# A change to a kernel

A Trainium2 kernel in raw Bass. Each change is traced through the code before it is run; then its result is given, and at the end why.

## The inputs

From the reference program:

~~~python
kernel_name = 'mk_audio_tower_d1_tok_audfeat2048_r4_778e33'
~~~

The reference program's inputs, by name, type and shape:

~~~text
x: float32 [64, 125, 64]
L0_tok_W: float32 [1024, 512]
L0_tok_b: float32 [512]
L0_tok_g1: float32 [1024]
L0_tok_b1: float32 [1024]
L0_tok_g2: float32 [512]
L0_tok_b2: float32 [512]
L0_attn_w_gate: float32 [2816, 512]
L0_attn_g_gate: float32 [512]
L0_attn_w_down: float32 [512, 1408]
L0_attn_g_down: float32 [1408]
L0_ffn_router_w: float32 [32, 512]
L0_ffn_w_gate: float32 [32, 512, 192]
L0_ffn_w_up: float32 [32, 512, 192]
L0_ffn_w_down: float32 [32, 192, 512]
~~~

## The kernel

This version passes the check below. Parts that the changes do not touch are left out, as marked.

~~~python
import concourse.bass as bass
from concourse import mybir
from contextlib import ExitStack
F32 = mybir.dt.float32
F32R = mybir.dt.float32r
BF16 = mybir.dt.bfloat16
F16 = mybir.dt.float16
I32 = mybir.dt.int32
ALU = mybir.AluOpType
ACT = mybir.ActivationFunctionType
AX = mybir.AxisListType
NB, NPATCH, TIN, FEAT = 64, 7, 16, 64
TOK = NB * NPATCH
NG, G = 4, TOK // 4
KIN = TIN * FEAT
KC = KIN // 128
D = 512
# ... lines 18 to 20 left out
NE, TOPK, IE = 32, 8, 192
P = 128
LIST = 32
LEAD = 4
FAR = 6
NL = 96
ROW = D + NE
ROWS = P + TOK
IB = IE - P
WG = 2 * 4 * IE
WCOLS = WG + 2 * D
MAGIC = 1.5 * 2.0 ** 23
QUANT_MAGIC = MAGIC + 0x3E00
R = 12
NLIST = 8
EPS6, EPS5 = 1e-6, 1e-5
UNPICKED = 1024.0
N_ROOTS = 6 * NG
def sought_early(t):
    return Tile(2 * t + 3) if t in (1, 2) else None
def sought_in(t):
    n = 2 * t + LEAD if t < FAR - LEAD else t + FAR
    return Tile(n) if n < NE else Quad(0, n - NE) if n < NE + 2 else None
def wait(eng, sem, value):
    if isinstance(value, int) and value <= 0:
        return
    eng.wait_ge(sem, value)
class Tile:
    def __init__(self, t):
        self.t, self.slot, self.two, self.four, self.eight = t, t % R, t % 2, t % 4, t % 8
    def upto(self, d=0):
        return self.t + d + 1
# ... lines 53 to 59 stand in the diff
    def __init__(self, k, i):
        self.k, self.i, self.two, self.eight = k, i, i, i
    def upto(self, d=0):
        return 2 * self.k + (NE + self.i + d + 1)
    def first_list(self):
        return NLIST * self.k + 4 * self.i
    def lists(self, u):
        return R * self.k + (NE + 4 * self.i + u + 1)
    def slot_of(self, u):
        return (NE + 4 * self.i + u) % R
    def loaded(self, u):
        return 16 * self.k + 16 * ((NE + 4 * self.i + u) // R + 1)
# ... lines 72 to 78 stand in the diff
    with eng.Fori(0, n_pairs) as k:
        yield k, n_pairs
def program(nc, x, w_tok, vecs, gb1, w_in, w_down, g_down, w_router, ffn, out):
    rows_dram = nc.dram_tensor("token_rows", (ROWS, ROW), F32).ap()
    acc_dram = [nc.dram_tensor(f"sum{n}", (ROWS, D), F32).ap() for n in range(2)]
    ctx = ExitStack()
    with ctx:
        def sb(name, shape, dt):
            return ctx.enter_context(nc.sbuf_tensor(name, shape, dt))
        def sem(name):
            return ctx.enter_context(nc.semaphore(name))
        big = sb("big", [128, 22 * D], F32)
        w_in_raw = big[:, :].rearrange("p (b d) -> p b d", b=22)
        scrap = sb("scrap", [128, 12 * D], F32)
        at = [0]
        def early(cols):
            at[0] += cols
            assert at[0] <= 12 * D
            return scrap[:, at[0] - cols:at[0]]
        h_work = early(2 * D)[0:G, :].rearrange("p (s d) -> p s d", s=2)
        q1_t = early(DC * TOK // 2).bitcast(BF16).rearrange("p (c t) -> p c t", c=DC)
        _, g2_bc, b2_bc, gin_bc = [early(D)[0:G, :] for _ in range(4)]
        gdn_bc = early(I1)[0:G, :]
        junk = early(3 * D // 2).bitcast(BF16)
        at[0] = 0
        rows = early(NG * ROW)[0:G, :].rearrange("p (g r) -> p g r", g=NG)
        early(4 * ROW)
# ... lines 106 to 111 stand in the diff
        w_t32 = w_t[:, :].bitcast(F32)
        spare = [0]
        def after(cols):
            spare[0] += cols
            assert spare[0] <= DC * I1
            return w_t32[:, spare[0] - cols:spare[0]]
        xr_t = after(2 * DC * G).rearrange("p (s c t) -> p s c t", s=2, c=DC)
        x_t = after(2 * DC * P).rearrange("p (s c t) -> p s c t", s=2, c=DC)
        h_t = after(2 * 2 * P).rearrange("p (s c t) -> p s c t", s=2, c=2)
        hid = after(2 * 2 * P).rearrange("p (s i) -> p s i", s=2)
        sg = after(IE)
        y = after(4 * D).rearrange("p (s d) -> p s d", s=4)
        place = after(TOK // 2).bitcast(F16)
        vec_row = w_t32[0:1, 0:4 * D]
        last = sb("last", [128, IC * D // 2 + IC * TOK // 2], F32)
        wd_t = last[:, 0:IC * D // 2].bitcast(BF16).rearrange("p (c d) -> p c d", c=IC)
        turned = last[:, IC * D // 2:IC * D // 2 + IC * TOK // 2]
        ring = sb("ring", [128, 4, WCOLS], F32)
        ring_flat = ring[:, :, :].rearrange("p s c -> p (s c)")
        xt = ring_flat[0:G, 0:NG * KIN].rearrange("p (g k) -> p g k", g=NG)
# ... lines 132 to 158 left out
        ident16 = sb("ident16", [128, 128], BF16)
        ident_h = sb("ident_h", [128, 128], F16)
# ... lines 161 to 166 left out
        ranked = sb("ranked", [128, 2 * TOK], F32)
        before = ranked[0:G, :].bitcast(BF16).rearrange("p (g t) -> p g t", g=NG)
# ... lines 169 to 178 left out
        top_exp = sb("top_exp", [G, NG, 8], F32)
        neg_max = sb("neg_max", [G, NG], F32)
        expo = sb("expo", [G, NG, NE], F32)
        psum8 = sb("psum8", [G, NG], F32)
        mask = sb("mask", [G, NG, NE], BF16)
        count = sb("count", [NE, 1], F32)
        n_over = sb("n_over", [NE, 1], F32)
        start = sb("start", [NE, 1], F32)
        iota_e = sb("iota_e", [NE, 1], F32)
        iota_e16 = sb("iota_e16", [NE, 1], F16)
        iota_t = sb("iota_t", [NE, NL], F32)
        before_e = sb("before_e", [NE, NE], F32)
        ones16 = sb("ones16", [NE, 128], F16)
        far16 = sb("far16", [1, NE], F16)
        t_a = sb("t_a", [NE, NL], F32)
        t_b = sb("t_b", [NE, NL], F32)
        owner = sb("owner", [NE, NL], F16)
        shift = sb("shift", [NE, NL], F16)
        owner_row = sb("owner_row", [1, NL], I32)
        pairs_f = sb("pairs_f", [1, 1], F32)
# ... lines 199 to 204 stand in the diff
        pick = sb("pick", [NE, 2, 128], F16)
        owns = sb("owns", [128, 2, NE], F32)
        gate_junk = sb("gate_junk", [128, 2, NE], F32)
        hit = sb("hit", [128, TOK], F16)
        idx_f = sb("idx_f", [128, 8], F32)
        idx = sb("idx", [128, 8], I32)
        add_idx = sb("add_idx", [128, 8], I32)
        warm_out = sb("warm_out", [1, 4], F32)
        ps = ctx.enter_context(nc.psum_tensor("ps", [128, 8, 512], F32))
        def bank(b, n=1):
            return ps[:, b:b + n, :].rearrange("p b c -> p (b c)")
        def q2t_parts(g):
            b, first = (6, 9) if g < 3 else (0, 6)
            return ((0, first), bank(b)), ((first, IC), bank(b + 1))
        def q1t_part(g):
            return ps[:, (4, 4, 7, 6)[g], 0:DC * G // 2]
        HALF = I1 // 2
        POOL_COLS = 5 * 128
        def gained(g):
            return 2 * g + 2 if g < NG - 1 else 2 * NG - 1
# ... lines 225 to 228 left out
        def got_at(s):
            return (s + 4) % 8
# ... lines 231 to 252 left out
        ld_got = [sem(f"ld_got{n}") for n in range(8)]
# ... lines 254 to 259 left out
        consts = sem("consts")
# ... lines 261 to 282 left out
        value_done = sem("value_done")
        sig_ready = sem("sig_ready")
        swi_ready = sem("swi_ready")
        ssq2_ready = sem("ssq2_ready")
        swg_ready = sem("swg_ready")
        swg_rest_ready = sem("swg_rest_ready")
        fscale_ready = sem("fscale_ready")
        scaled_ready = sem("scaled_ready")
        q2t_done = sem("q2t_done")
        q2t_ready = sem("q2t_ready")
        z_done = sem("z_done")
        z_read = sem("z_read")
        row_ready = sem("row_ready")
        xrt_done = sem("xrt_done")
        xrt_ready = sem("xrt_ready")
        logit_done = sem("logit_done")
        logit_read = sem("logit_read")
        max_ready = sem("max_ready")
        exp_ready = sem("exp_ready")
        gate_ready = sem("gate_ready")
# ... lines 303 to 308 stand in the diff
        count_done = sem("count_done")
        sum_ready = sem("sum_ready")
        count_ready = sem("count_ready")
        place_ready = sem("place_ready")
        over_ready = sem("over_ready")
        start_done = sem("start_done")
        owner_ready = sem("owner_ready")
        tables_done = sem("tables_done")
        table_ready = sem("table_ready")
        table_read = sem("table_read")
        pick_ready = sem("pick_ready")
        owns_ready = sem("owns_ready")
        weight_ready = sem("weight_ready")
        where_ready = sem("where_ready")
        spread_done = sem("spread_done")
        y_last = sem("y_last")
        both_ready = sem("both_ready")
        fin_pool = sem("fin_pool")
        h_ready = sem("h_ready")
        place_done = sem("place_done")
        hit_ready = sem("hit_ready")
        idx_ready = sem("idx_ready")
# ... lines 331 to 351 left out
        rows_v = rows_dram[0:TOK, :].rearrange("(p g) r -> p g r", g=NG)
        acc_v = [acc[0:TOK, :].rearrange("(p g) d -> p g d", g=NG) for acc in acc_dram]
        def bcast(v, n):
            return v.rearrange("(a n) -> a n", a=1).broadcast_to([G, n])
        @block.sync
        def _(sp):
# ... lines 358 to 378 left out
            sp.wait_ge(consts, 1)
            sp.dma_start(rows_dram[TOK:ROWS, :], zeros[:, :]).then_inc(rows_out, 16)
            for n in range(2):
                sp.dma_start(acc_dram[n][TOK:ROWS, :], zeros[:, 0:D]).then_inc(sums_ready, 16)
# ... lines 383 to 406 left out
            for g in range(NG):
                sp.wait_ge(row_ready, g + 1)
                sp.dma_start(rows_v[:, g, 0:D], rows[:, g, 0:D]).then_inc(rows_out, 16)
            sp.wait_ge(z_done, NG)
            load_expert(10)
            sp.wait_ge(gate_ready, NG)
            sp.dma_start(rows_v[:, :, D:ROW], rows[:, :, D:ROW]).then_inc(rows_out, 16)
# ... lines 414 to 418 left out
            for k, n_pairs in pairs_of(sp, pairs_i, table_ready):
# ... lines 420 to 434 left out
        def _(pool):
# ... lines 436 to 444 left out
            link(nc.gpsimd.tensor_copy(ident16[:, :], ident[:, :]))
            nc.gpsimd.tensor_copy(ident_h[:, :], ident[:, :])
# ... lines 447 to 455 left out
            nc.gpsimd.memset(zeros[:, :], 0.0).then_inc(consts, 1)
# ... lines 457 to 465 left out
                if g == 0:
                    pool.wait_ge(ld_late, 32)
                pool.wait_ge(swi_ready, g + 1)
                if g >= 2:
                    pool.wait_ge(q2t_done, g - 1)
                for a, b in ((0, HALF), (HALF, I1)) if g < NG - 1 else ((0, POOL_COLS),):
                    nc.gpsimd.tensor_tensor(swg[:, g % 2, a:b], swi[:, g % 2, a:b], gdn_bc[:, a:b], ALU.mult
                                            ).then_inc(swg_ready, 1)
                    yield
            def order_masks():
                link(nc.gpsimd.memset(before[:, :, :], 2.0))
                yield
                nc.gpsimd.affine_select(out=before[:, :, :], in_=before[:, :, :], compare_op=ALU.is_gt, fill=0.0,
                                        base=0, pattern=[[-G, NG], [1, TOK]], channel_multiplier=-1).then_inc(consts, 1)
                yield
            def routing_consts():
                link(nc.gpsimd.memset(before_e[:, :], 1.0))
                nc.gpsimd.affine_select(out=before_e[:, :], in_=before_e[:, :], compare_op=ALU.is_gt, fill=0.0,
                                        base=0, pattern=[[1, NE]], channel_multiplier=-1).then_inc(consts, 1)
                nc.gpsimd.memset(ones16[:, :], 1.0).then_inc(consts, 1)
# ... lines 486 to 492 stand in the diff
                if m == 0:
                    pool.wait_ge(tot_read, 2)
                w = w_down_raw[:, DOWN_PART[m]:DOWN_PART[m + 1], :]
                nc.gpsimd.tensor_scalar(w, w, wscale[:, 1:2], MAGIC, ALU.mult, ALU.add).then_inc(pool_level_ready, 1)
            masks = order_masks()
            gains = [down_gain(g) for g in range(NG)]
            root(3)
            next(masks)
            root()
            next(masks)
            root()
            routing_consts()
            root(5)
            levels_down(0)
            root()
            levels_down(1)
            levels_down(2)
            levels_down(3)
            root()
            next(gains[0])
            next(gains[0])
            next(gains[1])
            root()
            next(gains[1])
            root()
            next(gains[2])
            next(gains[2])
            root()
# ... lines 521 to 536 stand in the diff
                                                 oob_is_err=False).then_inc(ld_got[s], 16)
            def scatter(m):
                if m.t == NE - 1:
                    pool.wait_ge(y_last, 1)
                else:
                    pool.wait_ge(y_ready, m.upto())
                pool.wait_ge(add_ready, m.upto())
                if m.t >= 2:
                    pool.wait_ge(added[m.two], m.added() - 16)
                pool.sem_inc(scatter_go, 1)
                nc.gpsimd.indirect_dma_start(acc_dram[m.two][:, :],
# ... lines 548 to 555 stand in the diff
                    if m:
                        gather(m)
                if t % 2 and t >= 3:
                    scatter(Tile(t - 3))
                    scatter(Tile(t - 2))
            scatter(Tile(NE - 2))
            scatter(Tile(NE - 1))
            for k, n_pairs in pairs_of(pool, pairs_i, table_ready):
                for i in range(2):
                    gather(Quad(k + 1, i))
            for g in range(NG):
                for n in range(2):
                    pool.wait_ge(ld_part[n][g], 16)
                nc.gpsimd.tensor_tensor(part[0][:, g, :], part[0][:, g, :], part[1][:, g, :], ALU.add).then_inc(both_ready, 1)
            pool.wait_ge(both_ready, 2)
            pool.wait_ge(h_ready, 4 * n_pairs + 2)
# ... lines 572 to 578 stand in the diff
            act.dma_start(gb_c[:, :], gb1).then_inc(ld_patch, 16)
            def spread(n):
                act.wait_ge(bc_done, n)
                dst = (None, g2_bc, b2_bc, gin_bc)[n]
                nc.scalar.activation(dst[:, :], bank(2 + n)[0:G, :], ACT.Copy).then_inc(bc_ready, 1)
            def patch_half(g):
                act.wait_ge(t1_done, g + 1)
                if g == 0:
                    act.wait_ge(ld_patch, 16)
                if g >= 2:
                    act.wait_ge(tok_done, g - 1)
                for c in range(KC // 2):
                    last = nc.scalar.activation(patch_t[g % 2][:, c, :], patch_bank(g, c), ACT.Identity,
                                                scale=gb_c[:, c:c + 1], bias=gb_c[:, KC + c:KC + c + 1])
                last.then_inc(patch_act, 1)
            def prepare(n, func):
                nc.scalar.activation(warm_out[:, n:n + 1], ones[0:1, 0:1], func)
            scrapped = []
            def scrap(sem_, count):
                if scrapped:
# ... lines 599 to 638 left out
            act.wait_ge(consts, 1)
# ... lines 640 to 696 left out
            def copy_xrt(g):
# ... lines 698 to 700 left out
                nc.scalar.activation(xr_t[:, g % 2, :, :], bank(3 + g % 2)[:, 0:DC * G].rearrange("p (c t) -> p c t", c=DC),
                                     ACT.Copy).then_inc(xrt_ready, 1)
# ... lines 703 to 711 left out
            silu1(3)
            copy_q2t(1)
            scale2(2)
            square2(3)
            prepare(1, ACT.Exp)
            copy_q2t(2)
            scale2(3, last=False)
            scale2(3, first=False)
            copy_last_q2t(0)
            copy_xrt(0)
            copy_last_q2t(1)
            def exponents(g):
                act.wait_ge(max_ready, g + 1)
                nc.scalar.activation(top_exp[:, g, :], top8[:, g, :], ACT.Exp, bias=neg_max[:, g:g + 1],
                                     accum_out=psum8[:, g:g + 1]).then_inc(sum_ready, 1)
                nc.scalar.activation(expo[:, g, :], logits[:, g, :], ACT.Exp, bias=neg_max[:, g:g + 1]).then_inc(exp_ready, 1)
            copy_xrt(1)
            copy_xrt(2)
            exponents(0)
            copy_xrt(3)
# ... lines 732 to 738 stand in the diff
                act.wait_ge(xt_done, m.upto())
                nc.scalar.activation(x_t[:, m.two, :, :], bank(2 + m.two).rearrange("p (c t) -> p c t", c=4), ACT.Copy
                                     ).then_inc(xt_ready, 1)
            def silu(m):
                wait(act, hid_ready, m.upto(-1))
                nc.scalar.activation(sg[:, :], bank(m.two)[:, 0:IE], ACT.Silu).then_inc(silu_ready, 1)
            def y_out(m):
                act.wait_ge(y_done, m.upto())
                if m.t >= 4:
                    act.wait_ge(added[m.two], m.added() - 32)
                nc.scalar.activation(y[:, m.four, :], bank(4 + m.two), ACT.Copy).then_inc(y_ready, 1)
# ... lines 750 to 755 stand in the diff
                if t and t + 1 < NE:
                    x_turned(Tile(t + 1))
                if t % 2 and t >= 3:
                    y_out(Tile(t - 3))
                    y_out(Tile(t - 2))
                act.wait_ge(gu_done, t + 1)
                silu(m)
                if t == 0:
                    x_turned(Tile(1))
            for i in range(2):
                x_turned(Quad(0, i))
            y_out(Tile(NE - 2))
            for k, n_pairs in pairs_of(act, pairs_i, table_ready):
                two = [Quad(k, 0), Quad(k, 1)]
                for m in two:
                    act.wait_ge(gu_done, m.lists(3))
                    silu(m)
                for m in two:
                    y_list_out(m)
                for i in range(2):
                    x_turned(Quad(k + 1, i))
        @block.tensor
        def _(pe):
# ... lines 779 to 786 left out
            def keep_busy(count, b=3):
                for _ in range(count):
                    nc.tensor.matmul(bank(b)[:, 0:TOK], ident16[0:G, :], before[:, 0, :], start=True, stop=True)
# ... lines 790 to 812 left out
            def transpose_q1(g):
# ... lines 814 to 821 left out
                for c in range(DC):
                    last = nc.tensor.transpose(q1t_part(g)[:, c * G // 2:(c + 1) * G // 2].bitcast(F16),
                                               low_half(h_work[:, g % 2, c * 128:(c + 1) * 128]), ident_h[0:G, 0:G])
# ... lines 825 to 865 left out
            def turn_part(g, n):
                (a, b), dst = q2t_parts(g)[n]
                for c in range(a, b):
                    last = nc.tensor.transpose(dst[:, (c - a) * G // 2:(c - a + 1) * G // 2].bitcast(F16),
                                               low_half(swg[:, g % 2, c * 128:(c + 1) * 128]), ident_h[0:G, 0:G])
                return last
            def transpose_q2(g):
# ... lines 873 to 878 left out
                if g == 2:
                    pe.wait_ge(sig_ready, NG)
                    pe.wait_ge(consts, 2)
                    keep_busy(3, 2)
# ... lines 883 to 899 left out
            def transpose_row(g):
                pe.wait_ge(row_ready, g + 1)
                if g >= 2:
                    pe.wait_ge(xrt_ready, g - 1)
                for c in range(DC):
                    last = nc.tensor.transpose(bank(3 + g % 2)[:, c * G:(c + 1) * G], rows[:, g, c * 128:(c + 1) * 128],
# ... lines 906 to 916 left out
            pe.wait_ge(consts, 1)
# ... lines 918 to 956 left out
            keep_busy(9, 2)
# ... lines 958 to 968 left out
            def rank(g):
                pe.wait_ge(mask_ready, g + 1)
                nc.tensor.matmul(bank(0)[0:NE, g * G:(g + 1) * G], mask[:, g, :], unmask16[:, :], start=False, stop=False)
                return nc.tensor.matmul(bank(0)[0:NE, 0:TOK], mask[:, g, :], before[:, g, :], start=False, stop=g == NG - 1)
            pe.wait_ge(consts, 11)
            nc.tensor.matmul(bank(0)[0:NE, 0:TOK], far16[:, :], ones16[0:1, 0:1].broadcast_to([1, TOK]), start=True, stop=False)
# ... lines 975 to 983 left out
            def place_row(m):
                pe.wait_ge(idx_ready, m.upto(-1))
                nc.tensor.matmul(bank(7)[:, 0:TOK], ident16[:, m.t:m.t + 1].broadcast_to([128, 128]), place[:, :],
                                 start=True, stop=True).then_inc(place_done, 1)
            def place_lists(m):
                pe.wait_ge(idx_ready, m.upto(-1))
                pe.wait_ge(pick_ready, 2 * m.k + (m.i + 1))
                nc.tensor.matmul(bank(7)[:, TOK:TOK + NE], pick[:, m.i, :], ident_h[0:NE, 0:NE], start=True, stop=True)
                nc.tensor.matmul(bank(7)[:, 0:TOK], pick[:, m.i, :], place[0:NE, :], start=True, stop=True).then_inc(place_done, 1)
            def gate_up(m):
                wg = gate_up_of(m.slot)
                pe.wait_ge(xt_ready, m.upto())
                pe.wait_ge(ld_gu[m.slot], m.loaded())
                wait(pe, hid_ready, m.upto(-2))
                dst = bank(m.two)[:, 0:2 * IE].rearrange("p (n i) -> p n i", n=2)
                for c in range(4):
                    last = nc.tensor.matmul(dst, x_t[:, m.two, c, :], wg[:, :, c, :], start=c == 0, stop=c == 3)
                last.then_inc(gu_done, 1)
            def gate_up_lists(m, first=0, end=4):
                if first == 0:
                    pe.wait_ge(xt_ready, m.upto())
                    pe.wait_ge(hid_ready, m.upto(-2))
                for c in range(first, end):
                    for u in range(4):
                        n, rows_ = m.slot_of(u), slice(u * LIST, (u + 1) * LIST)
                        if c == 0:
                            pe.wait_ge(ld_gu[n], m.loaded(u))
                        last = nc.tensor.matmul(bank(m.two)[rows_, 0:2 * IE].rearrange("p (n i) -> p n i", n=2),
# ... lines 1012 to 1019 stand in the diff
                last.then_inc(xt_done, 1)
            def down_two(t):
                for m in (Tile(t), Tile(t + 1)):
                    pe.wait_ge(ht_ready, m.upto())
                    wait(pe, y_ready, m.upto(-2))
                    nc.tensor.matmul(bank(4 + m.two), h_t[:, m.two, 0, :], down_of(m.slot), start=True, stop=False)
                for m in (Tile(t), Tile(t + 1)):
                    rows_ = rest_rows(m.slot)
                    nc.tensor.matmul(bank(4 + m.two), h_t[rows_, m.two, 1, :], pair_rest_of(m.slot), start=False, stop=True
                                     ).then_inc(y_done, 1)
            def down_lists(m, first=0, end=2):
                if first == 0:
                    pe.wait_ge(ht_ready, m.upto())
                    pe.wait_ge(y_ready, m.upto(-2 - m.i))
                    pe.wait_ge(y_last, 1)
                for c in range(first, end):
                    for u in range(4):
                        n, rows_ = m.slot_of(u), slice(u * LIST, (u + 1) * LIST)
                        if c == 0:
                            pe.wait_ge(ld_rest[n], m.rest_loaded())
# ... lines 1040 to 1044 left out
            def transpose_h(m):
                pe.wait_ge(hid_ready, m.upto())
                wait(pe, ht_ready, m.upto(-1))
                nc.tensor.transpose(bank(6)[:, 0:P], hid[:, m.two, 0:P], ident[:, :])
                if isinstance(m, Tile):
                    a = P - IB * m.two
                    last = nc.tensor.transpose(bank(6)[:, P:2 * P], hid[:, m.two, a:a + P], ident[:, :])
                else:
                    nc.tensor.transpose(bank(6)[:, P:2 * P], hid[:, m.two, P - IB:IE], ident[:, :])
                    last = nc.tensor.transpose(bank(6)[0:IB, P:2 * P], hid[:, m.two, P:IE], ident[:, :])
                last.then_inc(ht_done, 1)
            def spread_lists(two):
                for g, i in ((0, 0), (1, 0), (0, 1), (2, 0), (1, 1), (3, 0), (2, 1), (3, 1)):
                    m = two[i]
                    if g == 0:
                        pe.wait_ge(y_ready, m.upto(-1))
                        pe.wait_ge(where_ready, 2 * m.k + (m.i + 1))
                    last = nc.tensor.matmul(bank(g)[0:G, :], where[:, m.i, g * G:(g + 1) * G], y_list[:, m.i, :],
                                            start=m.i == 0, stop=m.i == 1)
                    if m.i == 1:
                        last.then_inc(spread_done, 1)
            def list_starts():
                pe.wait_ge(over_ready, 1)
                nc.tensor.matmul(bank(6)[0:NE, 2 * P:2 * P + 1], before_e[:, :], n_over[:, :], start=True, stop=True)
                nc.tensor.matmul(bank(6)[0:1, 2 * P + 1:2 * P + 2], n_over[:, :], ones[0:NE, 0:1], start=True, stop=True
                                 ).then_inc(start_done, 1)
            def list_tables():
                pe.wait_ge(owner_ready, 1)
                nc.tensor.matmul(bank(6)[:, 2 * P:2 * P + NL], ones16[:, :], shift[:, :], start=True, stop=True)
# ... lines 1074 to 1089 stand in the diff
                if sought_early(t):
                    place_row(sought_early(t))
                    gate_up(Tile(t))
                    place_row(sought_in(t))
                elif t == 0:
# ... lines 1095 to 1100 stand in the diff
                        place_row(m)
                    elif m:
                        place_lists(m)
                    gate_up(Tile(t))
                if t and t % 2 == 0:
                    transpose_h(Tile(t - 1))
                if t % 2 == 0:
                    if t == 4:
                        pe.wait_ge(ht_ready, t)
                        list_starts()
                    if t == 8:
                        pe.wait_ge(ht_ready, t)
                        list_tables()
                    if t:
                        down_two(t - 2)
                    if t == 4:
                        pe.wait_ge(table_read, 1)
                    if t == 8:
                        pe.wait_ge(table_ready, 2)
                    transpose_h(Tile(t))
            for i in range(2):
                transpose_x(Quad(0, i))
            transpose_h(Tile(NE - 1))
            down_two(NE - 2)
            for k, n_pairs in pairs_of(pe, pairs_i, table_ready):
# ... lines 1126 to 1143 left out
        def _(dve):
# ... lines 1145 to 1229 left out
            def weight_scale(which, size, nth):
                dve.wait_ge(tot_done, nth)
# ... lines 1232 to 1235 left out
                dve.wait_ge(tot_read, nth)
# ... lines 1237 to 1279 left out
            def row(g, n):
                nc.vector.tensor_scalar(rows[:, g, 0:D], h[:, g, :], mean(ROWS_, g), get_power(n), ALU.subtract, ALU.mult
                                        ).then_inc(row_ready, 1)
# ... lines 1283 to 1292 left out
            dve.wait_ge(consts, 1)
# ... lines 1294 to 1369 left out
            residual(2)
            row(1, norms[1])
            norms[2] = row_norm(2)
            row(2, norms[2])
            residual(3)
            norms[3] = row_norm(3)
            top(0)
            row(3, norms[3])
            top(1)
            top(2)
            def shares(a, b):
                dve.wait_ge(sum_ready, b)
                link(nc.vector.reciprocal(psum8[:, a:b], psum8[:, a:b]))
                dve.wait_ge(exp_ready, b)
                dve.wait_ge(mask_ready, b)
                for g in range(a, b):
                    nc.vector.scalar_tensor_tensor(rows[:, g, D:ROW], expo[:, g, :], psum8[:, g:g + 1], mask[:, g, :],
                                                   ALU.mult, ALU.mult).then_inc(gate_ready, 1)
            shares(0, 2)
            top(3)
# ... lines 1390 to 1407 stand in the diff
                    dve.wait_ge(added[m.two], m.added() - 64)
                nc.vector.tensor_copy(add_idx[:, m.eight:m.eight + 1], idx[:, m.eight:m.eight + 1]).then_inc(add_ready, 1)
            def weigh(m, gate):
                dve.wait_ge(silu_ready, m.upto())
                wait(dve, ht_done, m.upto(-2))
                nc.vector.scalar_tensor_tensor(hid[:, m.two, 0:IE], bank(m.two)[:, IE:2 * IE], gate, sg[:, :],
                                               ALU.mult, ALU.mult).then_inc(hid_ready, 1)
            def turn_back(m):
                dve.wait_ge(ht_done, m.upto())
                nc.vector.tensor_copy(h_t[:, m.two, :, :], bank(6)[:, 0:2 * P].rearrange("p (c t) -> p c t", c=2)
                                      ).then_inc(ht_ready, 1)
            def list_counts():
                dve.wait_ge(count_ready, 1)
                link(nc.vector.tensor_scalar(n_over[:, :], count[:, :], 1.0 / LIST, 0.5 - 0.5 / LIST, ALU.mult, ALU.add))
                link(nc.vector.tensor_scalar(n_over[:, :], n_over[:, :], MAGIC, -MAGIC, ALU.add, ALU.add))
                nc.vector.tensor_scalar(n_over[:, :], n_over[:, :], 0.0, None, ALU.max).then_inc(over_ready, 1)
            def list_owners():
                dve.wait_ge(start_done, 1)
                link(nc.vector.tensor_scalar(pairs_f[:, :], bank(6)[0:1, 2 * P + 1:2 * P + 2], 0.125, 0.4375, ALU.mult, ALU.add))
                nc.vector.tensor_copy(start[:, :], bank(6)[0:NE, 2 * P:2 * P + 1]).then_inc(table_read, 1)
                dve.wait_ge(table_read, 1)
                link(nc.vector.tensor_scalar(pairs_f[:, :], pairs_f[:, :], MAGIC, -MAGIC, ALU.add, ALU.add))
                nc.vector.tensor_scalar(pairs_i[:, :], pairs_f[:, :], 1.0, None, ALU.max).then_inc(table_ready, 1)
                link(nc.vector.tensor_scalar(t_a[:, :], iota_t[:, :], start[:, 0:1], None, ALU.subtract))
                link(nc.vector.tensor_scalar(t_b[:, :], t_a[:, :], 0.0, None, ALU.is_ge))
                link(nc.vector.scalar_tensor_tensor(t_b[:, :], t_a[:, :], n_over[:, 0:1], t_b[:, :], ALU.is_lt, ALU.mult))
                nc.vector.tensor_copy(owner[:, :], t_b[:, :])
                nc.vector.scalar_tensor_tensor(shift[:, :], t_a[:, :], 2.0 * LIST, t_b[:, :], ALU.mult, ALU.mult
                                               ).then_inc(owner_ready, 1)
            def pick_lists(m):
                n = m.first_list()
                cols = slice(n, n + 4) if isinstance(n, int) else bass.ds(n, 4)
                nc.vector.tensor_copy(pick[:, m.i, :].rearrange("e (n o) -> e n o", o=LIST),
                                      owner[:, cols].rearrange("e (n o) -> e n o", o=1).broadcast_to([NE, 4, LIST])
                                      ).then_inc(pick_ready, 1)
            def list_sought():
                dve.wait_ge(tables_done, 1)
                for u in range(4):
                    rows_ = slice(u * LIST, (u + 1) * LIST)
                    nc.vector.tensor_scalar(sought[rows_, :], bank(6)[rows_, 2 * P + u:2 * P + NL:4], iota_p2[rows_, 0:1],
# ... lines 1448 to 1455 stand in the diff
                    find(sought_early(t))
                elif t and sought_in(t):
# ... lines 1458 to 1464 stand in the diff
                if t == 3:
                    list_counts()
                if t == 4:
                    list_owners()
                if t == 8:
                    list_sought()
                    for i in range(2):
                        pick_lists(Quad(0, i))
                    dve.sem_inc(h_ready, 4)
                if t % 2 == 0:
                    turn_back(m)
                keep(m)
            turn_back(Tile(NE - 1))
            m = Tile(NE - 1)
            dve.wait_ge(y_done, m.upto())
            dve.wait_ge(added[m.two], m.added() - 32)
            nc.vector.tensor_copy(y[:, m.four, :], bank(4 + m.two)).then_inc(y_last, 1)
            for k, n_pairs in pairs_of(dve, pairs_i, table_ready):
                two = [Quad(k, 0), Quad(k, 1)]
                for m in two:
                    nc.vector.tensor_scalar(where[:, m.i, :], token[:, :], idx_f[:, m.i:m.i + 1], None, ALU.is_equal
# ... lines 1486 to 1488 left out
                for m in two:
                    dve.wait_ge(ld_got[m.eight], m.gathered())
                    dve.wait_ge(owns_ready, 2 * k + (m.i + 1))
                    nc.vector.scalar_tensor_tensor(gate_junk[:, m.i, :], got[:, got_at(m.eight), D:ROW], 1.0, owns[:, m.i, :],
# ... lines 1493 to 1497 left out
                for i in range(2):
                    find(Quad(k + 1, i))
# ... lines 1500 to 1504 left out
            for g in range(2, NG):
                dve.wait_ge(both_ready, g + 1)
                dve.wait_ge(h_ready, 4 * n_pairs + (g + 1))
                nc.vector.tensor_tensor(result[:, g, :], part[0][:, g, :], h[:, g, :], ALU.add).then_inc(fin_ready, 1)
def laid_out(x, w_tok, b_tok, g1, b1, g2, b2, w_in, g_in, w_down, g_down, w_router, we_gate, we_up, we_down):
    import numpy as np
    rest = np.zeros((NE, P, D), we_down.dtype)
    rest[:, 0:IB] = we_down[:, P:IE]
    rest[0::2, IB:P] = we_down[1::2, P:IE]
    return {
        "in_x": x[:, 0:NPATCH * TIN, :].reshape(TOK, KIN),
# ... lines 1516 to 1522 left out
        "in_ffn": np.concatenate([w.reshape(NE, P, 4 * IE) for w in (we_gate, we_up)] + [we_down[:, 0:P], rest], axis=2),
# ... lines 1524 to 1540 left out
~~~

## The check

Each version is built for the chip and then run in the instruction-level simulator with its race detector on. The run must end, and the outputs must be finite and agree with the reference within bounds. A version can fail by a data race, a semaphore race, a deadlock, NaN or inf, wrong values, a read of memory that it has not written, or a refusal by the build. The simulator fills memory that was never written with NaN and refuses most reads of bytes that still belong to an earlier tile.

## Change 1, to the kernel above

~~~diff
--- before.py
+++ after.py
@@ -53,7 +53,7 @@
     def loaded(self):
         return 16 * (self.t // R + 1)
     def gathered(self):
-        return 16 * (self.t // 8 + 1)
+        return 16 * (self.t // 8 + (1 if self.eight else 0))
     def added(self):
         return 16 * (self.t // 2 + 1)
 class Quad:
@@ -72,7 +72,7 @@
     def rest_loaded(self):
         return 16 * self.k + 16
     def gathered(self):
-        return 16 * self.k + 16 * (NE // 8 + 1)
+        return 16 * self.k + 16 * (NE // 8 + self.i)
 def pairs_of(eng, pairs_i, table_ready):
     eng.wait_ge(table_ready, 2)
     n_pairs = eng.value_load(pairs_i[0:1, 0:1], min_val=1, max_val=11)
@@ -106,6 +106,7 @@
         got = scrap[:, 0:8 * ROW].rearrange("p (s r) -> p s r", s=8)
         early(TOK)
         y_list = early(2 * D).rearrange("p (s d) -> p s d", s=2)
+        chosen = y_list[0:G, 0, 0:NG * P].rearrange("p (g t) -> p g t", g=NG)
         swg = big[0:G, 22 * D - 2 * I1:22 * D].rearrange("p (s i) -> p s i", s=2)
         w_t = sb("w_t", [128, DC * 2 * I1], BF16)
         w_t4 = w_t[:, :].rearrange("p (c o) -> p c o", c=DC)
@@ -199,6 +200,7 @@
         pairs_i = sb("pairs_i", [1, 1], I32)
         token = sb("token", [128, TOK], F16)
         no_row = sb("no_row", [128, 1], F32)
+        iota_two = sb("iota_two", [G, P], F32)
         iota_p2 = sb("iota_p2", [128, 1], F32)
         sought = sb("sought", [128, NL // 4], F32)
         gate_w = sb("gate_w", [128, 2], F32)
@@ -303,6 +305,12 @@
         rows_out = sem("rows_out")
         sums_ready = sem("sums_ready")
         gather_go = sem("gather_go")
+        rank_turned = sem("rank_turned")
+        chosen_ready = sem("chosen_ready")
+        chosen_done = sem("chosen_done")
+        chosen_out = sem("chosen_out")
+        share_done = sem("share_done")
+        share_ready = sem("share_ready")
         scatter_go = sem("scatter_go")
         mask_ready = sem("mask_ready")
         rank_done = sem("rank_done")
@@ -486,7 +494,8 @@
                 nc.gpsimd.memset(far16[:, :], UNPICKED).then_inc(consts, 1)
                 for t, pattern, base, mult in ((iota_e, [[0, 1]], 0, 1), (iota_e16, [[0, 1]], 0, 1), (iota_t, [[1, NL]], 0, 0),
                                                (token, [[1, NG], [NG, G]], -TOK, -1),
-                                               (no_row, [[0, 1]], TOK, 1), (iota_p2, [[0, 1]], 0, 2)):
+                                               (no_row, [[0, 1]], TOK, 1), (iota_p2, [[0, 1]], 0, 2),
+                                               (iota_two, [[2, P]], 0, 0)):
                     nc.gpsimd.iota(t[:, :], pattern=pattern, base=base, channel_multiplier=mult,
                                    allow_small_or_imprecise_dtypes=True).then_inc(consts, 1)
             def levels_down(m):
@@ -521,16 +530,18 @@
             next(gains[3])
             root(1 + NG)
             nc.gpsimd.memset(place[:, :], 0.0).then_inc(consts, 1)
-            def gather(m):
+            def gather(m, nth=None):
                 s = m.eight
-                pool.wait_ge(idx_ready, m.upto())
+                pool.wait_ge(idx_ready, nth or m.upto())
+                if isinstance(m, Tile) and m.t == LEAD:
+                    pool.wait_ge(share_done, 1)
                 if isinstance(m, Quad) and not isinstance(m.k, int):
                     pool.wait_ge(hid_ready, m.upto(-2))
                 else:
                     wait(pool, hid_ready, m.upto(-8))
                 pool.sem_inc(gather_go, 1)
                 rows_ = bass.IndirectOffsetOnAxis(ap=idx[:, s:s + 1], axis=0)
-                if isinstance(m, Tile) and m.t < 8:
+                if isinstance(m, Tile) and m.t <= 8:
                     nc.gpsimd.indirect_dma_start(got[:, got_at(s), :], None, rows_dram[:, :], rows_).then_inc(ld_got[s], 16)
                 else:
                     nc.gpsimd.indirect_dma_start(got[:, got_at(s), :], None, rows_dram[:, :], rows_, bounds_check=TOK - 1,
@@ -548,8 +559,8 @@
                                              bass.IndirectOffsetOnAxis(ap=add_idx[:, m.eight:m.eight + 1], axis=0),
                                              y[:, m.four, :], None, compute_op=ALU.add).then_inc(added[m.two], 16)
             pool.wait_ge(rows_out, 16 * (NG + 2))
-            for t in range(LEAD):
-                gather(Tile(t))
+            for t in range(1, LEAD):
+                gather(Tile(t), t)
             pool.wait_ge(sums_ready, 16 * 2 * (NG + 1))
             for t in range(NE):
                 for m in (sought_early(t), sought_in(t)):
@@ -572,7 +583,7 @@
             for g in range(2):
                 nc.gpsimd.tensor_tensor(result[:, g, :], part[0][:, g, :], h[:, g, :], ALU.add).then_inc(fin_pool, 1)
             for i in range(2):
-                pool.wait_ge(ld_got[i], 16 * n_pairs + 16 * (NE // 8 + 1))
+                pool.wait_ge(ld_got[i], 16 * n_pairs + 16 * (NE // 8 + i))
         @block.scalar
         def _(act):
             act.dma_start(vec_row, vecs.rearrange("(a n) -> a n", a=1)).then_inc(ld_vec, 16)
@@ -732,7 +743,7 @@
             for g in range(1, NG):
                 exponents(g)
             act.wait_ge(rank_done, 1)
-            act.wait_ge(consts, 12)
+            act.wait_ge(consts, 13)
             nc.scalar.activation(place[0:NE, :], bank(0)[0:NE, 0:TOK], ACT.Copy).then_inc(place_ready, 1)
             prepare(2, ACT.Silu)
             def x_turned(m):
@@ -750,6 +761,8 @@
             def y_list_out(m):
                 act.wait_ge(y_done, m.lists(3))
                 nc.scalar.activation(y_list[:, m.i, :], bank(4 + m.i), ACT.Copy).then_inc(y_ready, 1)
+            act.wait_ge(chosen_done, 1)
+            nc.scalar.activation(got[:, got_at(0), 0:D], bank(3), ACT.Copy).then_inc(chosen_out, 1)
             x_turned(Tile(0))
             for t in range(NE):
                 m = Tile(t)
@@ -1012,8 +1025,31 @@
                                                 x_t[:, m.two, c, rows_], gate_up_of(n)[:, :, c, :], start=c == 0, stop=c == 3)
                         if c == 3:
                             last.then_inc(gu_done, R - NLIST + 1 if m.i == 1 and u == 3 else 1)
+            first_tile = Tile(0)
+            def turn_ranks():
+                for g in range(NG):
+                    last = nc.tensor.matmul(bank(2)[0:G, 4 + g:5 + g], place[:, g * G:(g + 1) * G], ident_h[:, 0:1],
+                                            start=True, stop=True)
+                last.then_inc(rank_turned, 1)
+            def choose_rows():
+                for g in range(NG):
+                    pe.wait_ge(chosen_ready, g + 1)
+                    last = nc.tensor.matmul(bank(3), chosen[:, g, :], rows[:, g, 0:D], start=g == 0, stop=g == NG - 1)
+                last.then_inc(chosen_done, 1)
+            def choose_shares():
+                pe.wait_ge(gate_ready, NG)
+                pe.wait_ge(count_ready, 1)
+                for g in range(NG):
+                    last = nc.tensor.matmul(bank(1)[:, 16:17], chosen[:, g, :], rows[:, g, D:D + 1], start=g == 0, stop=g == NG - 1)
+                last.then_inc(share_done, 1)
+            def first_place(t, b):
+                nc.tensor.matmul(bank(b)[:, 0:TOK], ident16[:, t:t + 1].broadcast_to([128, 128]), place[:, :],
+                                 start=True, stop=True).then_inc(place_done, 1)
             def transpose_x(m):
-                pe.wait_ge(ld_got[m.eight], m.gathered())
+                if m is first_tile:
+                    pe.wait_ge(chosen_out, 1)
+                else:
+                    pe.wait_ge(ld_got[m.eight], m.gathered())
                 wait(pe, xt_ready, m.upto(-2))
                 for c in range(4):
                     last = nc.tensor.transpose(bank(2 + m.two)[:, c * P:(c + 1) * P], got[:, got_at(m.eight), c:D:4], ident[:, :])
@@ -1074,16 +1110,15 @@
                 nc.tensor.matmul(bank(6)[0:1, 2 * P + NL:2 * P + 2 * NL], iota_e16[:, :], owner[:, :], start=True, stop=True
                                  ).then_inc(tables_done, 1)
             pe.wait_ge(place_ready, 1)
-            for t, b in ((0, 7), (1, 4), (2, 5), (3, 6)):
-                nc.tensor.matmul(bank(b)[:, 0:TOK], ident16[:, t:t + 1].broadcast_to([128, 128]), place[:, :],
-                                 start=True, stop=True).then_inc(place_done, 1)
-            pe.wait_ge(count_ready, 1)
-            for n in range(LEAD):
-                pe.wait_ge(idx_ready, n + 1)
-                keep_busy(3)
-            pe.wait_ge(gather_go, 3)
-            keep_busy(4)
-            transpose_x(Tile(0))
+            turn_ranks()
+            first_place(1, 4)
+            pe.wait_ge(row_ready, NG)
+            choose_rows()
+            first_place(2, 5)
+            first_place(3, 6)
+            first_place(0, 7)
+            transpose_x(first_tile)
+            choose_shares()
             for t in range(NE):
                 if t and t + 1 < NE:
                     transpose_x(Tile(t + 1))
@@ -1095,6 +1130,7 @@
                     gate_up(Tile(t))
                     place_row(sought_in(t))
                     transpose_x(Tile(1))
+                    pe.wait_ge(share_ready, 1)
                 else:
                     m = sought_in(t)
                     if isinstance(m, Tile):
@@ -1390,18 +1426,19 @@
             shares(2, NG)
             dve.wait_ge(count_done, 1)
             nc.vector.tensor_scalar(count[:, :], bank(1)[0:NE, 0:1], 1.0, -float(P), ALU.mult, ALU.add).then_inc(count_ready, 1)
-            def find(m, b=7):
+            def find(m, b=7, nth=None):
                 s = m.eight
+                nth = nth or m.upto()
                 mine = iota_p2[:, 0:1]
                 if isinstance(m, Quad):
                     q = 2 * m.k + m.i
                     mine = sought[:, q:q + 1] if isinstance(q, int) else sought[:, bass.ds(q, 1)]
-                dve.wait_ge(place_done, m.upto())
+                dve.wait_ge(place_done, nth)
                 if isinstance(m, Quad):
                     nc.vector.tensor_copy(owns[:, m.i, :], bank(7)[:, TOK:TOK + NE]).then_inc(owns_ready, 1)
                 nc.vector.scalar_tensor_tensor(hit[:, :], bank(b)[:, 0:TOK], mine, token[:, :], ALU.is_equal, ALU.mult,
                                                accum_out=idx_f[:, s:s + 1]).then_inc(hit_ready, 1)
-                dve.wait_ge(hit_ready, m.upto())
+                dve.wait_ge(hit_ready, nth)
                 nc.vector.tensor_scalar(idx[:, s:s + 1], idx_f[:, s:s + 1], no_row[:, 0:1], None, ALU.add).then_inc(idx_ready, 1)
             def keep(m):
                 if m.t >= 8:
@@ -1448,8 +1485,15 @@
                                             2.0 * (P - u * LIST), ALU.add, ALU.add)
                 nc.vector.tensor_copy(owner_row[:, :], bank(6)[0:1, 2 * P + NL:2 * P + 2 * NL]).then_inc(table_ready, 1)
                 dve.wait_ge(table_ready, 2)
-            for t, b in ((0, 7), (1, 4), (2, 5), (3, 6)):
-                find(Tile(t), b)
+            dve.wait_ge(rank_turned, 1)
+            dve.wait_ge(consts, 12)
+            for g in range(NG):
+                nc.vector.tensor_scalar(chosen[:, g, :], iota_two[:, :], bank(2)[0:G, 4 + g:5 + g], None, ALU.is_equal
+                                        ).then_inc(chosen_ready, 1)
+            for nth, (t, b) in enumerate(((1, 4), (2, 5), (3, 6), (0, 7)), 1):
+                find(Tile(t), b, nth)
+            dve.wait_ge(share_done, 1)
+            nc.vector.tensor_copy(got[:, got_at(0), D:D + 1], bank(1)[:, 16:17]).then_inc(share_ready, 1)
             for t in range(NE):
                 m = Tile(t)
                 if sought_early(t):
@@ -1458,7 +1502,10 @@
                     find(sought_in(t))
                 if t and t % 2 == 0:
                     turn_back(Tile(t - 1))
-                dve.wait_ge(ld_got[m.eight], m.gathered())
+                if t:
+                    dve.wait_ge(ld_got[m.eight], m.gathered())
+                else:
+                    dve.wait_ge(share_ready, 1)
                 weigh(m, got[:, got_at(m.eight), D + t:D + t + 1])
                 if t == 0 or sought_early(t):
                     find(sought_in(t))
~~~

### Trace

1. Hunks in order.
 - `Tile.gathered` and `Quad.gathered`: `ld_got[0]` expects one gather fewer.
 - `chosen`: a view of `y_list[0:G, 0, :]` in `scrap`. `iota_two`: a new [G, 128] F32 tensor. Six new semaphores.
 - `iota_two` adds one `consts` increment; ACT's wait goes from 12 to 13.
 - `gather`: `nth`, a `share_done` wait at Tile(4), full gather up to t = 8, Tile(0) no longer gathered; the final Pool wait changes.
 - ACT copies bank 3 into `got[:, 4, 0:D]`.
 - PE: `turn_ranks` (bank 2), `choose_rows` (bank 3), `choose_shares` (bank 1), placement order 1, 2, 3, 0; a `share_ready` wait at t = 0. The waits on `idx_ready` and `gather_go` go, and `count_ready` moves.
 - DVE: `chosen`, finds in order 1, 2, 3, 0, the copy of column D, and the `share_ready` wait.

2. Counts of `ld_got`. Slot 0 is gathered by tiles 8, 16, 24, then Quad(0,0). Tile 8 gives 16*(1+0) = 16, tile 24 gives 48, Quad(0,0) gives 16*4 = 64: first, third and fourth increments. Slot 1 is gathered by 1, 9, 17, 25, then Quad(0,1): 16*(4+1) = 80, the fifth. The final wait `16 * n_pairs + 16 * (NE // 8 + i)` names Quad(n_pairs, i), the last one gathered. All agree.

3. Counts of `consts`. Zeros 1, `before` 2, `before_e` 3, `ones16` 4, `far16` 5, seven iotas 6 to 12, `place` memset 13. DVE's 12 covers `iota_two`, ACT's 13 covers the memset. PE's 11 still covers `far16` and `ones16`. All increments come from one Pool queue, strict FIFO according to the Trainium skill's PSUM page.

4. Order of `idx_ready`. PE issues places 1, 2, 3, 0 in banks 4, 5, 6, 7. DVE's finds use nth 1 to 4 with the same banks, and Pool's `gather(Tile(t), t)` waits 1, 2, 3. Tile 4 waits 5, and its find is the fifth. `place_row(Tile(4))` in bank 7 waits `m.upto(-1)` = 4, which is Tile 0's find, the reader of bank 7. So bank 7 does not need the removed PE waits.

5. Does `chosen` pick the right rows? `turn_ranks` multiplies `place[:, g*G:(g+1)*G]` transposed by `ident_h[:, 0:1]`, giving expert 0's place for each of 112 tokens, on partitions. Both operands are F16, and rows 32 to 127 of `place` are zero from the memset. `token`'s pattern `[[1, NG], [NG, G]]` makes column g*G+t the token NG*t+g, which is `rows[t, g]` under `(p g)`. `iota_two` holds 2j, the same scale as `iota_p2`, multiplier 2. Unpicked places start at `UNPICKED` = 1024, above 254. An unfilled list position gives a zero column, matching the zero rows TOK+p a gather would fetch. Both operands of the one-hot product are F32.

6. Legality of the compare: `iota_two` is SBUF F32, the scalar is `bank(2)[0:G, 4+g:5+g]`, a [P, 1] F32 pointer in PSUM. The skill's two-PSUM-input limit excludes pointer scalars, and only one operand is PSUM anyway. Output is [112, 128] F32, legal.

7. Memory of `chosen`. Offsets: `rows` 0 to 2176, reserve to 4352, `early(TOK)` to 4800, `y_list` to 5824, so `chosen` is 4800 to 5312. The earlier layout puts `gdn_bc` from 3968, so they overlap. Could Pool still be reading it in `down_gain`? Its `swg_ready` feeds the PE transposes, then the projection, rows, logits, masks, rank and `place_ready`; `rank_turned` is after all of them. `y_list_out` overwrites it in the pair loop, after `y_done`, long after `choose_shares` on the PE queue.

8. Memory of `got` index 4: columns 2176 to 2720, outside `rows`, over the old norm broadcasts, whose work precedes the rows. ACT writes all 128 partitions of 0:D, DVE writes column D. `transpose_x` reads c:D:4 after `chosen_out`; `weigh` at t = 0 reads only D+0 after `share_ready`. Columns D+1 onward stay unwritten by these two; does tile 8 read D+8? The gather for t <= 8 has no bounds check, and indices up to TOK+127 lie inside ROWS, so every row is written. It waits `hid_ready` >= 1, after tile 0's weigh, and that in turn follows ACT's copy through PE.

9. Gathers over `rows`. Slots 4 to 7 land at indices 0 to 3, columns 0 to 2176, the very bytes that `choose_rows` and `choose_shares` read. Tile 4 is the first such gather (t = 0's `sought_in`), and `pool.wait_ge(share_done, 1)` stands before it; 5, 6 and 7 follow on the same queue. PE completes matmuls in program order, so `share_done` covers `choose_rows` as well. The DMA of rows to DRAM is covered by `rows_out`.

10. PSUM banks.
 - Bank 2: DVE reads it for `chosen`; `choose_rows` has waited `chosen_ready` 4 before `transpose_x(first_tile)` writes it.
 - Bank 3: `copy_xrt(2)` has read it before the ranks. ACT reads the chosen rows; PE waits `chosen_out` before `transpose_x(Tile(1))` writes it.
 - Bank 1: DVE's count read ends with `count_ready`, waited before `choose_shares`. DVE's column read ends with `share_ready`. `gate_up(Tile(1))` writes bank 1, and its `hid_ready` wait is 0, so it alone would not guard; `pe.wait_ge(share_ready, 1)` at t = 0 precedes it.
 - Bank 0 is written by `gate_up(Tile(0))` after `place_ready`, ACT's read.
 - Every accumulation group that the change adds starts with `start=True`, and no other group is open in its bank meanwhile.

11. Deadlock. PE: `turn_ranks` needs only `place_ready`. DVE then makes four `chosen` without needing PE. PE finishes `choose_rows`, places 2, 3, 0, and waits `chosen_out`; ACT needs only `chosen_done`. `choose_shares` needs `gate_ready` 4 and `count_ready`, both earlier on DVE. DVE's four finds need four `place_done`, all issued before PE's `chosen_out` wait; then `share_done`, then `share_ready`. At t = 0 PE runs `gate_up`, `place_row(4)`, `transpose_x(Tile(1))`, which waits on gather 1; that gather needs only `idx_ready` 1 and `rows_out`. Pool's stop at Tile 4 comes after gathers 1 to 3. No cycle.

12. `gather_go` now counts one fewer. The printed waiter, PE's `pe.wait_ge(gather_go, 3)`, is removed. Whether SP waits on it lies in lines left out, so that stays undecided here.

13. Space: `iota_two` adds 512 bytes per partition; the total cannot be formed from the printed lines, and growth is small.

14. Weighing. No printed line yields a fault. The riskiest access is the reuse of bank 1 for the shares just ahead of `gate_up(Tile(1))`, closed by `pe.wait_ge(share_ready, 1)`; next is the overlay of `rows`, closed by the `share_done` wait. The residual risk is an unseen `gather_go` or `consts` count. The forecast is that it should pass.

Verdict before the run: it passes the check (chance of passing: 83 in 100).

### Result

The version passed the check.

## Why change 1 passed

A near version produced NaN or inf:

~~~text
NonfiniteError: scrap has 9 nan elements, 7.03125%
~~~

From that version to this one:

~~~diff
--- before.py
+++ after.py
@@ -542,5 +542,5 @@
                 pool.sem_inc(gather_go, 1)
                 rows_ = bass.IndirectOffsetOnAxis(ap=idx[:, s:s + 1], axis=0)
-                if isinstance(m, Tile) and m.t < 8:
+                if isinstance(m, Tile) and m.t <= 8:
                     nc.gpsimd.indirect_dma_start(got[:, got_at(s), :], None, rows_dram[:, :], rows_).then_inc(ld_got[s], 16)
                 else:
~~~

The weak place is slot 0 of `got`. Tile 0 is no longer gathered. ACT fills `got[:, got_at(0), 0:D]`, DVE fills only column `D:D + 1`, and no printed line of the routing phase writes columns D+1 onward before tile 8. Tile 8 is now that slot's first gather, and its `weigh` reads column D+8.

The near version kept `m.t < 8`, so tile 8 took the branch with `bounds_check=TOK - 1, oob_is_err=False`. List positions without a token have indices from TOK up, and the code implies that their rows are skipped and the old bytes stay. Its message, "scrap has 9 nan elements, 7.03125%", fits one [128, 1] column: 9/128 = 7.03125%. Likely this is `weigh`'s gate operand with nine unfilled positions; the message names no instruction.

With `m.t <= 8` the gather has no bounds check. Indices reach at most TOK+127, inside ROWS = P + TOK, and those rows come from `zeros`, so all 128 partitions get a whole row. In the earlier kernel tile 0's own unchecked gather did this for the slot. The rule comes from the code and the check's NaN fill.

On a chip. No chip run of this version is shown, and a pass in the simulator leaves that open.

The trace in hindsight. The forecast was right. Step 8 decided it: it asked whether columns D+1 onward are written before tile 8 reads D+8, and closed on the unchecked gather for t <= 8; the near version's NaN confirms that point. Step 14 ranked bank 1 and the overlay of `rows` as riskiest, while the near run broke at step 8's place. The offset of `gdn_bc` in step 7 rests on DC, which is not printed, as does step 8's remark on the old broadcasts. The result settles the open doubts over `gather_go` in step 12 and space in step 13.

To carry over. When a change replaces a slot's first full load with a partial fill, find the next load into that slot and check that it writes every row and column later read, especially if a bounds check lets it skip rows.
